# A change to a kernel

A Trainium2 kernel in raw Bass. Each change is traced through the code before it is run; then its result is given, and at the end why.

## The inputs

From the reference program:

~~~python
kernel_name = 'mk_gps_d2_gnn_r16_8a53b7'
~~~

The reference program's inputs, by name, type and shape:

~~~text
x: float32 [625, 768]
src: int32 [20000]
dst: int32 [20000]
L0_gnn_W1: float32 [768, 768]
L0_gnn_b1: float32 [768]
L0_gnn_W2: float32 [768, 768]
L0_gnn_b2: float32 [768]
L0_mix_w_map: float32 [2304, 768]
L0_mix_g_k: float32 [64]
L0_mix_b_k: float32 [64]
L0_mix_g_v: float32 [64]
L0_mix_b_v: float32 [64]
L0_mix_w_out: float32 [768, 768]
L0_mix_b_out: float32 [768]
L0_ffn_gate_w: float32 [8, 768]
L0_ffn_w1: float32 [8, 768, 192]
L0_ffn_b1: float32 [8, 192]
L0_ffn_w2: float32 [8, 192, 768]
L0_ffn_b2: float32 [8, 768]
L1_gnn_W1: float32 [1024, 768]
L1_gnn_att_src1: float32 [8, 128]
L1_gnn_att_dst1: float32 [8, 128]
L1_gnn_b1: float32 [1024]
L1_gnn_W2: float32 [768, 1024]
L1_gnn_att_src2: float32 [1, 768]
L1_gnn_att_dst2: float32 [1, 768]
L1_gnn_b2: float32 [768]
L1_mix_w_qkv: float32 [768, 2304]
L1_mix_w_proj: float32 [768, 768]
L1_mix_b_proj: float32 [768]
L1_ffn_Wr: float32 [8, 768]
L1_ffn_W1: float32 [8, 3072, 768]
L1_ffn_b1: float32 [8, 3072]
L1_ffn_W2: float32 [8, 768, 3072]
L1_ffn_b2: float32 [8, 768]
L1_ffn_sW1: float32 [3072, 768]
L1_ffn_sb1: float32 [3072]
L1_ffn_sW2: float32 [768, 3072]
L1_ffn_sb2: float32 [768]
~~~

## The kernel

This version passes the check below. Parts that the changes do not touch are left out, as marked.

~~~python
from contextlib import ExitStack
import concourse.bass as bass
from concourse import mybir
F32 = mybir.dt.float32
F32R = mybir.dt.float32r
F16 = mybir.dt.float16
BF16 = mybir.dt.bfloat16
U16 = mybir.dt.uint16
I32 = mybir.dt.int32
U32 = mybir.dt.uint32
ACT = mybir.ActivationFunctionType
ALU = mybir.AluOpType
AX_X = mybir.AxisListType.X
P = 128
T = 625
TT = (T + P - 1) // P
TP = TT * P
LAST = T - (TT - 1) * P
SIZES = [P] * (TT - 1) + [LAST]
D = 768
KD = D // P
HALF = D // 2
# ... lines 23 to 25 left out
TM = T // 2 + 1
# ... lines 27 to 33 left out
E = 8
# ... lines 35 to 41 left out
NCH = H1 // HALF
CAPS = [256, 240, 208, 176, 160, 160, 128, 128]
MAIN = 2
# ... lines 45 to 52 stand in the diff
LN_EPS = 1e-5
SLOPE = 0.2
SPANS = [(0, 320), (320, 306)]
DEPTH = 4
HOT = 7
# ... lines 58 to 60 left out
        self.semaphore, self.n, self.base = semaphore, 0, 0
    def one(self):
        self.n += 1
        return self.semaphore, 1
    def dma(self):
        self.n += 16
        return self.semaphore, 16
    def now(self):
        return self.semaphore, self.n
    def mark(self):
        self.base = self.n
    def at(self, n):
        return self.semaphore, self.base + n
# ... lines 74 to 83 left out
def parts_of_16(n):
    whole = n // 16 * 16
    return [(0, whole), (whole, n - whole)]
def tok(t):
# ... lines 88 to 97 stand in the diff
    def pair(name, shape, scope=None):
        return sb(name + "_hi", shape, F32R, scope), sb(name + "_lo", shape, F32R, scope)
    signals = {}
    def sig(name):
        if name not in signals:
            signals[name] = Signal(ctx.enter_context(nc.semaphore(name)))
        return signals[name]
    def sigs(*names):
        found = [sig(n) for n in names]
        for s in found:
            s.mark()
        return found
    def stage_end(*ended):
        for engine in (act, dve, pool, sp):
            for s in ended:
                engine.wait_ge(*s.now())
    psum = [ctx.enter_context(nc.psum_tensor(f"bank{i}", [P, 512], F32)) for i in range(8)]
    ring = Ring(pe, psum)
    dve_own, act_own, pool_own = sig("vector_own"), sig("scalar_own"), sig("pool_own")
    def own_step(instruction):
        instruction.then_inc(*dve_own.one())
        dve.wait_ge(*dve_own.now())
# ... lines 120 to 122 left out
    order = mix_order("mix0") + [(f"gnn0_w{n}", i) for n in (1, 2) for i in range(2)]
    for half in range(2):
# ... lines 125 to 150 left out
        whole = sb("packed_counts", [P, TT, TM], I32, scope)
# ... lines 152 to 170 left out
    earlier = [[k for k in range(i) if slot[k] == slot[i]] for i in range(len(order))]
    landed = [sig(f"weight_landed{i}") for i in range(DEPTH + 1)]
    w_hi, w_lo = sig("weight_hi_made"), sig("weight_lo_made")
# ... lines 174 to 206 left out
        whole_, upper_, _ = buffers(i)
# ... lines 208 to 262 left out
    bias0 = sb("bias_row", [P, D])
    expert_number = sb("expert_by_load", [P, E], I32)
    stats = sb("ln_stats", [P, TT, 2, 6])
    moments = sb("ln_moments", [P, TT, 2])
# ... lines 267 to 273 stand in the diff
    def first_pool():
        pool.memset(ident[:, :], 0.0).then_inc(*constants.one())
        pool.wait_ge(*constants.now())
        pool.affine_select(out=ident[:, :], in_=ident[:, :], compare_op=ALU.not_equal, fill=1.0,
                           base=0, pattern=[[-1, P]], channel_multiplier=1).then_inc(*constants.one())
# ... lines 279 to 286 left out
    def first_sync():
        sp.dma_start(x[:, 0:TT - 1, :], ins["x"][0:(TT - 1) * P, :].rearrange("(t p) d -> p t d", p=P)).then_inc(*x_in.dma())
        sp.wait_ge(blank.semaphore, 1)
        for a0, n in parts_of_16(LAST):
            sp.dma_start(x[a0:a0 + n, TT - 1, :], ins["x"][(TT - 1) * P + a0:(TT - 1) * P + a0 + n, :]).then_inc(*x_in.dma())
        for n, name in enumerate(("src", "dst")):
            for a0, rows in parts_of_16(EP):
                sp.dma_start(edges_i[a0:a0 + rows, n, :], ins[name][a0:a0 + rows, :]).then_inc(*edges_in_.dma())
        weights_load(DEPTH - 1)
# ... lines 296 to 306 stand in the diff
    first_scalar()
    def layer_norm(xn, *x_ready, scalar_meanwhile=None, vector_meanwhile=None):
        var, std, normed, turned, xT_hi, xT_lo = sigs("ln_variance", "ln_deviation", "ln_normed", "xT_turned", "xT_hi", "xT_lo")
# ... lines 310 to 358 left out
    row_in, row_added = sig("row_landed"), sig("row_added")
# ... lines 360 to 371 left out
    def counting_attention():
# ... lines 373 to 379 left out
        scope = ExitStack()
# ... lines 381 to 614 left out
        def vector():
# ... lines 616 to 659 left out
            def lower_halves(n):
                dve.wait_ge(*kv_ready.at((n + 1) * 2 * TT))
# ... lines 662 to 668 stand in the diff
                    for h in range(2):
                        blk = slice(h * DH, (h + 1) * DH)
                        dve.tensor_scalar(attf[blk, i, blk], head_banks[i][blk, h * DH:(h + 1) * DH], 1.0 / T, None, ALU.mult).then_inc(*heads_kept.one())
# ... lines 672 to 733 left out
        ring.banks, ring.until, ring.k = psum[0:3], ring.until[0:3], 0
# ... lines 735 to 739 left out
        ring.banks, ring.until, ring.k = psum, ring.until + [packed.now()] * 5, 0
# ... lines 741 to 744 left out
    def graph_convolutions(xT_ready):
# ... lines 746 to 749 left out
        scope = ExitStack()
# ... lines 751 to 757 left out
        h_banks, deg_banks, z_banks, y_banks = [], [], [], []
        rows = ("gnn0_b2", "mix0_b")
        row_in.mark()
        row_added.mark()
# ... lines 762 to 768 stand in the diff
# ... lines 769 to 900 left out
    numbered = sig("experts_numbered")
# ... lines 902 to 907 left out
    def over_e(ap):
        return ap.unsqueeze(2).broadcast_to([P, TT, E])
# ... lines 910 to 918 left out
        hot = sb(name + "_one_hot", [P, 2, TT, E], F32, scope)
        work = sb(name + "_work", [P, TT, E], F32, scope)
        rest = sb(name + "_rest", [P, TT, E], F32, scope)
        gates = sb(name + "_gates", [P, 2, TT, E], F32, scope)
# ... lines 923 to 972 left out
        scope = ExitStack()
        p = sb("ffn0_p", [P, TT, E], F32, scope)
        m = sb("ffn0_m", [P, 2, TT], F32, scope)
        gate, gp, gT, best, number, hot, work, rest, gates = router_memory("ffn0", scope)
# ... lines 977 to 985 left out
        logit_banks, gate_banks, hid_banks, pick_banks, y_banks, count_banks = [], [], [], [], [], []
# ... lines 987 to 1157 left out
        scope = ExitStack()
# ... lines 1159 to 1165 left out
        rows = [bias0[:, n * HALF:(n + 1) * HALF] for n in range(2)]
# ... lines 1167 to 1424 left out
    def graph_attention(xT_ready, x_ready):
# ... lines 1426 to 1441 left out
        total = sb("gat_total", [P, 2, 2, TT], F32, gat)
# ... lines 1443 to 1445 left out
        ZS, XS = 7, DEPTH
# ... lines 1447 to 1465 left out
        h_banks, turn_banks, row_banks, ex_banks, z_banks, y_banks, o_banks = [], [], [], [], [], [], []
# ... lines 1467 to 1500 left out
        def sync():
# ... lines 1502 to 1514 left out
            for n, name in enumerate(("gat_as2", "gat_ad2")):
                sp.dma_start(att2[n], spread_row(ins[name], D)).then_inc(*att_in.dma())
            sp.wait_ge(*aggregated(3))
            weights_load(c0 + 8 + DEPTH - 1)
# ... lines 1519 to 1525 stand in the diff
            pool.affine_select(out=pick_f, in_=pick_f, compare_op=ALU.not_equal, fill=1.0,
                               base=0, pattern=[[-1, 2], [0, P]], channel_multiplier=1).then_inc(*pick_filled.one())
            for t in range(TT):
                pool.tensor_scalar(edge_w[:, t, :], count[:, t, :], float(NO_EDGE), NEG, ALU.is_equal, ALU.mult).then_inc(*terms_made.one())
# ... lines 1530 to 1631 left out
                    turn_unit(N1 + i - 3, e_exp.at(N1 + i - 3 + 1))
# ... lines 1633 to 1639 stand in the diff
            def rows_turned(grp):
# ... lines 1641 to 1888 left out
    def sparse_experts(x_ready):
        c0 = place["ffn1_w1", "shared", 0]
# ... lines 1891 to 1912 stand in the diff
            sb("hidden_lo_used", [P, 2 * 3 * CAP], F32, scope)
            fifth_raw = sb("weight_raw_fifth", [P, WC], F32, scope)
        hs = pair("hidden", [P, 2, 3, TP], moe)
# ... lines 1916 to 1922 stand in the diff
        xe = [part[:, :, :].rearrange("p k n -> p (k n)")[:, 0:KD * 2 * CAP].rearrange("p (k a n) -> p k a n", k=KD, a=2) for part in xT]
        tiles_of = [[(n * P, min(P, width - n * P)) for n in range((width + P - 1) // P)] for width in CAPS]
        turns_until = [sum(2 * len(tiles) for tiles in tiles_of[:r]) for r in range(E + 1)]
        slot_bank, y_banks, yT_banks = psum[7], psum[4:8], psum[2:8]
# ... lines 1927 to 1932 left out
        ring.banks, ring.until, ring.k = psum[0:7], ring.until[0:7], 0
        scope = ExitStack()
        gate, gp, gT, best, e_number, hot, work, rest, gates = router_memory("ffn1", scope)
        logits = sb("ffn1_logits", [P, TT, E], F32, scope)
        b2p = pair("ffn1_b2", [E, D], scope)
        chosen_f = sb("chosen_f", [P, TT, E], F32, scope)
        chosen = sb("chosen", [P, TT, E], F32R, scope)
        before_f = sb("before_f", [P, P], F32, scope)
        before = sb("before", [P, P], F32R, scope)
        rank = sb("rank", [P, TT, E], F32, scope)
        total = sb("tokens_of_expert", [P, E], F32, scope)
        key = sb("expert_key", [P, E], F32, scope)
        pairs = sb("expert_pairs", [P, E, E], F32, scope)
        by_rank = sb("expert_at_rank", [P, E, E], F32, scope)
        e_rank = sb("rank_of_expert", [P, E], F32, scope)
        ids = sb("expert_by_load_f", [P, E], F32, scope)
# ... lines 1949 to 1965 stand in the diff
        logit_rows = sb("logits_of_experts", [E, TP], F32, scope)
        hot_slot = (count[:, :, :].bitcast(F16), sb("one_hot_slot", [P, TT, TP], F16, scope)[:, :, :])
        b1_pairs = hot_slot[1].rearrange("p t n -> p (t n)")[:, 0:2 * E * H1 // P * E].bitcast(F32).rearrange("p (r c e) -> p r c e", r=E, e=E)
        b1s = sb("shared_b1", [P, H1 // P], F32, scope)
        logit_banks, gate_banks, rank_banks, gb_banks, total_banks = [], [], [], [], []
# ... lines 1971 to 1977 stand in the diff
            sp.dma_start(bias0[:, :], spread_row(ins["shared_b2"], D)).then_inc(*b2_in.dma())
            sp.dma_start(b1e[:, :, :], ins["ffn1_b1"]).then_inc(*b1_in.dma())
            weights_load(c0 + 6)
            sp.wait_ge(*row_added.at(TT + 1))
            sp.dma_start(bias0[0:E, :], ins["ffn1_b2"]).then_inc(*b2_in.dma())
            weights_load(e0)
        def gather(e):
            if e >= E:
                return
# ... lines 1987 to 1992 stand in the diff
        def gpsimd():
            pool.affine_select(out=before_f[:, :], in_=ones_f[:, :], compare_op=ALU.is_ge, fill=0.0,
                               base=-1, pattern=[[1, P]], channel_multiplier=-1).then_inc(*before_filled.one())
# ... lines 1996 to 2011 stand in the diff
            gather(1)
# ... lines 2013 to 2020 stand in the diff
# ... lines 2021 to 2054 left out
            if SLOTS < step < STEPS:
                for e in [step - SLOTS - 2] if step < STEPS - 1 else [E - 2, E - 1]:
                    if e < 0:
                        continue
                    if e == 0:
                        pe.wait_ge(*number_made.at(1))
                        if slot_bank_free is not None:
                            pe.wait_ge(*slot_bank_free)
# ... lines 2063 to 2069 stand in the diff
            r = e % 2
            n, c = divmod(j, 2)
            rows = tiles_of[e][n][1]
            pe.wait_ge(*gathered[r].at(16 * sum(len(tiles_of[i]) for i in range(r, e + 1, 2))))
# ... lines 2074 to 2184 left out
        def route_scalar(step):
# ... lines 2186 to 2194 left out
            if step == TOP_TWO:
                act.wait_ge(*logits_full.at(3))
                act.activation(logits[:, :, :], logit_banks[2][:, 0:TT * E].rearrange("p (t e) -> p t e", e=E), ACT.Copy).then_inc(*logits_kept.one())
                act.wait_ge(*best_apart.at(1))
                act.activation(weights2[:, 1, :], weights2[:, 1, :], ACT.Exp).then_inc(*best_exp.one())
                act.wait_ge(*chosen_cut.at(1))
# ... lines 2201 to 2206 stand in the diff
        def turn_scalar(e, j):
            r = e % 2
# ... lines 2209 to 2214 stand in the diff
                act.wait_ge(*r_full.at(3 * NCH * (e - 1)))
            act.wait_ge(*turned.at(i + 1))
            act.activation(xe[r][:, 3 * c:3 * c + 3, 0, a0:a0 + rows],
# ... lines 2218 to 2224 stand in the diff
                upper(at(hs, ALL, r, ALL, slice(T + 1, TP)), hst[:, 0, 0:3 * (TP - T - 1)].rearrange("p (m n) -> p m n", m=3)).then_inc(*pad_hi.one())
# ... lines 2226 to 2254 left out
        def routed_scalar():
            def hidden_part(e, i):
                act.wait_ge(*r_full.at(i + 1))
                act.wait_ge(*(r_lo.at(i - 2) if i >= 3 else sh_lo.at(6 * NCH)))
                act.activation(ht[:, i % 3, 0:CAPS[e]], r_banks[i][:, 0:CAPS[e]], ACT.Identity,
                               bias=b1r[:, e, i % (3 * NCH):i % (3 * NCH) + 1]).then_inc(*r_part.one())
            def hidden_upper(e, i):
                g, m = divmod(i, 3)
# ... lines 2263 to 2268 stand in the diff
                before_ = e - 1 - ASIDE[0]
                act.wait_ge(*chunk_done.at(NCH * e))
                if before_:
                    act.wait_ge(*y_turned.at(turns_until[e - 1] - turns_until[ASIDE[0]]))
                for d in Y_OUT[c, m]:
                    act.activation(yT[:, d, 0:CAPS[e - 1]], yT_banks[d][:, 0:CAPS[e - 1]], ACT.Copy).then_inc(*y_part.one())
            def y_turn_scalar(e, j):
                n, half = divmod(j, 2)
# ... lines 2277 to 2285 stand in the diff
                    if c < NCH:
                        g = NCH * e + c
                        weight_read[place["ffn1_w1", e, c]] = r_full.at(3 * (g + 1))
# ... lines 2289 to 2294 left out
                        hidden_part(e, 3 * g + 2)
# ... lines 2296 to 2301 stand in the diff
                    for j in pieces(e + 1, c):
# ... lines 2303 to 2305 left out
                            y_turn_scalar(e - 1, j)
# ... lines 2307 to 2318 stand in the diff
                lower(at(gp, ALL, ALL, ALL), gate[:, :, :]).then_inc(*gate_lo.one())
            if step == TOP_TWO:
                dve.wait_ge(*logits_kept.at(3))
                top_two_vector(logits[:, :, :], best, e_number, hot, work, rest)
# ... lines 2323 to 2354 left out
            if step == ORDER:
# ... lines 2356 to 2361 left out
                own_step(dve.tensor_reduce(e_rank[:, :], pairs[:, :, :], AX_X, ALU.add))
                own_step(dve.tensor_tensor(by_rank[:, :, :], of_r(iota8[:, 0, :]), of_e(e_rank[:, :]), ALU.is_equal))
                own_step(dve.tensor_tensor(pairs[:, :, :], by_rank[:, :, :], of_e(iota8[:, 0, :]), ALU.mult))
                own_step(dve.tensor_reduce(ids[:, :], pairs[:, :, :], AX_X, ALU.add))
# ... lines 2366 to 2406 stand in the diff
                    dve.wait_ge(*slot_hot_used.at(e - 1))
                for t in range(TT):
                    dve.tensor_scalar(hot_slot[e % 2][:, t, :], iota_h[:, :], here_r[:, t, e:e + 1], None, ALU.is_equal).then_inc(*slot_hot.one())
            if step == STEPS - 1:
# ... lines 2411 to 2495 left out
        sync()
# ... lines 2497 to 2503 stand in the diff
        yT = sb("ffn1_y_turned", [P, KD, CAPS[ASIDE[0]]], F32, moe)
        gpsimd()
        routed_tensor()
        routed_scalar()
# ... lines 2508 to 2543 stand in the diff
                    for k in range(3):
                        end = pe.transpose(psum[c][:, k * P:(k + 1) * P], xg[:, 0, 0, (3 * c + k) * P:(3 * c + k + 1) * P], ident[:, :])
                    end.then_inc(*s_pe.one())
# ... lines 2547 to 2557 stand in the diff
                    end.then_inc(*s_pe.one())
            def scalar():
                for c in range(2):
                    act.wait_ge(*s_pe.at(c + 1))
# ... lines 2562 to 2564 left out
                for c in range(NCH):
                    for n, landed_ in enumerate((s_w0, s_w1)):
                        act.wait_ge(*landed_.at(16 * (c + 1)))
                        act.wait_ge(*s_pe.at(2 + 4 * c))
# ... lines 2569 to 2583 stand in the diff
                    lower(at(xT, ALL, slice(3 * c, 3 * c + 3), slice(0, P)), src).then_inc(*s_dve.one())
                for c in range(NCH):
                    for n in range(2):
                        dve.wait_ge(*s_act.at(2 + 8 * c + n + 1))
# ... lines 2588 to 2597 left out
        with ExitStack() as spill:
            some = nc.values_load(any_overflow[0:1, 0:1], min_val=0, max_val=1)
            with nc.If(some > 0):
                with nc.Fori(0, E) as rank_number:
                    with nc.Fori(0, EXTRA) as extra:
                        tile_number = nc.snap(rank_number * EXTRA + extra, min_val=0, max_val=E * EXTRA - 1)
                        slots = nc.snap(rank_number * TT + extra + 1, min_val=0, max_val=E * TT - 1)
# ... lines 2605 to 2642 stand in the diff
    c = w.shape[1] // n
# ... lines 2644 to 2646 left out
def kernel(**inputs):
# ... lines 2648 to 2681 left out
    arrays = {name: np.ascontiguousarray(value) for name, value in arrays.items()}
# ... lines 2683 to 2690 stand in the diff
~~~

## The check

Each version is built for the chip and then run in the instruction-level simulator with its race detector on. The run must end, and the outputs must be finite and agree with the reference within bounds. A version can fail by a data race, a semaphore race, a deadlock, NaN or inf, wrong values, a read of memory that it has not written, or a refusal by the build. The simulator fills memory that was never written with NaN and refuses most reads of bytes that still belong to an earlier tile.

## Change 1, to the kernel above

~~~diff
--- before.py
+++ after.py
@@ -45,8 +45,9 @@
 CAP = MAIN * P
 ASIDE = range(2, 6)
 assert all(2 * CAPS[r] <= 512 for r in ASIDE)
-ROWS = [sum(CAPS[:r]) for r in range(E + 1)]
 EXTRA = TT - 1
+SLOT_TILES = [P * n for n in range(TT - 1)] + [T - P]
+ROW = D + E
 NEG = -1.0e30
 NO_EDGE = 30000
 assert NE < NO_EDGE < 2 ** 15
@@ -88,10 +89,10 @@
     return slice(t * P, (t + 1) * P)
 def at(pair, *index):
     return pair[0].__getitem__(index), pair[1].__getitem__(index)
-def build(nc, ins, out, slots_dram, result_dram):
+def build(nc, ins, out, slots_dram):
     with ExitStack() as ctx:
-        program(nc, ins, out, slots_dram, result_dram, ctx)
-def program(nc, ins, out, slots_dram, result_dram, ctx):
+        program(nc, ins, out, slots_dram, ctx)
+def program(nc, ins, out, slots_dram, ctx):
     pe, act, dve, pool, sp = nc.tensor, nc.scalar, nc.vector, nc.gpsimd, nc.sync
     def sb(name, shape, dt=F32, scope=None):
         return (scope or ctx).enter_context(nc.sbuf_tensor(name, shape, dt))
@@ -267,7 +268,7 @@
     rstd = sb("ln_rstd", [P, TT])
     constants, ones_made = sig("constants_made"), sig("ones_made")
     x_in, edges_in_ = sig("x_landed"), sig("edges_landed")
-    zeroed, blank = sig("overflow_rows_zeroed"), sig("blank_made")
+    blank = sig("blank_made")
     with ExitStack() as scope:
         iota_i = sb("iota_int", [P, TP], I32, scope)
         edges_i = sb("edges_int", [EP, 2, EC], I32, scope)
@@ -296,11 +297,6 @@
     def first_scalar():
         act.wait_ge(constants.semaphore, 3)
         act.activation(ones[:, :], ones_f[:, :], ACT.Copy).then_inc(*ones_made.one())
-        act.wait_ge(blank.semaphore, 2)
-        act.wait_ge(*x_in.now())
-        act.wait_ge(*edges_in_.now())
-        act.dma_start(result_dram[ROWS[E]:ROWS[E] + E * EXTRA * P, :].rearrange("(n p) d -> p n d", p=P),
-                      bias0[:, :].unsqueeze(1).broadcast_to([P, E * EXTRA, D])).then_inc(*zeroed.dma())
     first_pool()
     first_vector()
     first_sync()
@@ -662,7 +658,7 @@
                 dve.wait_ge(*kv_hi.at(n + 1))
                 lower(at(kvp, ALL, n % KV, ALL, ALL), kv[:, n % 2, :, :]).then_inc(*kv_lo.one())
             def per_head(grp):
-                dve.wait_ge(*zeroed.now())
+                dve.wait_ge(*blank.now())
                 for pr in range(3):
                     i = 3 * grp + pr
                     dve.wait_ge(*heads_full.at(i + 1))
@@ -762,7 +758,6 @@
         def sync():
             sp.dma_start(bcol[:, :], ins["gnn0_b1"]).then_inc(*b1_in.dma())
             weights_load(c0 + 2 + DEPTH - 1)
-            sp.wait_ge(*zeroed.now())
             rows_load(rows)
             weights_load(c0 + 4 + DEPTH - 1)
         def tensor():
@@ -1519,7 +1514,7 @@
             sp.wait_ge(*scored2.at(TT + 1))
             sp.wait_ge(*h2_lo.at(TT))
             sp.wait_ge(*x_kept.at(16))
-            sp.dma_start(x[:, :, :], slots_dram.rearrange("(t p) d -> p t d", p=P)).then_inc(*x_back.dma())
+            sp.dma_start(x[:, :, :], slots_dram[:, 0:D].rearrange("(t p) d -> p t d", p=P)).then_inc(*x_back.dma())
         def gpsimd():
             pool.memset(pick_f, 0.0).then_inc(*pick_filled.one())
             pool.wait_ge(*pick_filled.now())
@@ -1633,7 +1628,7 @@
         def scalar():
             act.activation(edge_log[:, :, :], count[:, :, :], ACT.Ln).then_inc(*log_made.one())
             act.wait_ge(*x_ready)
-            act.dma_start(slots_dram.rearrange("(t p) d -> p t d", p=P), x[:, :, :]).then_inc(*x_kept.dma())
+            act.dma_start(slots_dram[:, 0:D].rearrange("(t p) d -> p t d", p=P), x[:, :, :]).then_inc(*x_kept.dma())
             act.wait_ge(*pick_filled.at(2))
             act.activation(pick[:, :, :], pick_f, ACT.Copy).then_inc(*pick_made.one())
             act.wait_ge(*b1_in.at(16))
@@ -1891,22 +1886,22 @@
         e0 = place["ffn1_w1", 0, 0]
         (xn_stored, b1_in, b1s_in, pad_made, pad_hi, pad_lo, sh_full, sh_relu, sh_hi, sh_lo, shy_full, x_added, best_apart, best_exp,
          before_filled, before_made, number_made, chosen_sum, chosen_cut, chosen_made, rank_full, rank_kept, b2_in, b2_hi, b2_lo,
-         gate_b2_full, total_full, total_kept, rows_by_rank, ordered, b1_ordered, overflow_known, rows_summed, rows_cut, rows_known, slot_hot, slot_hot_used, tokens_known, gathered0, gathered1,
-         r_full, r_part, r_sum, r_hi, r_lo, chunk_done, y_part, y_sum, y_turned, y_kept, rows_stored0, rows_stored1) = sigs(
+         gate_b2_full, total_full, total_kept, rows_by_rank, ordered, b1_ordered, overflow_known, gates_by_load, gates_stored, slot_hot, slot_hot_used, tokens_known, gathered0, gathered1,
+         r_full, r_part, r_sum, r_hi, r_lo, chunk_done, y_part, y_sum, y_turned, y_kept, rows_added0, rows_added1, row_gates_kept, out_stored) = sigs(
             "tokens_stored", "ffn1_b1_landed", "hidden_bias_landed", "pads_blank", "pads_hi", "pads_lo", "hidden_full", "hidden_acted", "hidden_hi", "hidden_lo",
             "sum_full", "sum_added", "softmax_shifted", "softmax_exp", "before_filled", "before_made", "token_number_made", "chosen_sum",
             "chosen_cut", "chosen_made", "rank_full", "rank_kept", "expert_b2_landed", "expert_b2_hi", "expert_b2_lo",
-            "gate_b2_full", "total_full", "total_kept", "row_tables_made", "experts_ordered", "ffn1_b1_ordered", "overflow_known", "rows_summed", "rows_cut", "rows_known", "one_hot_made", "one_hot_used", "tokens_known",
+            "gate_b2_full", "total_full", "total_kept", "row_tables_made", "experts_ordered", "ffn1_b1_ordered", "overflow_known", "gates_by_load", "gates_stored", "one_hot_made", "one_hot_used", "tokens_known",
             "row_back0", "row_back1", "routed_full", "routed_part", "routed_sum", "routed_hi", "routed_lo",
-            "routed_chunk_done", "att_hi", "att_lo", "heads_full", "routed_y_kept", "rows_stored0", "rows_stored1")
+            "routed_chunk_done", "att_hi", "att_lo", "heads_full", "routed_y_kept", "rows_added0", "rows_added1", "row_gates_kept", "out_stored")
         row_added.mark()
-        gathered, rows_stored = (gathered0, gathered1), (rows_stored0, rows_stored1)
+        gathered, rows_added = (gathered0, gathered1), (rows_added0, rows_added1)
         moe = ExitStack()
-        slot_row = sb("slot_row", [P, 2, TT], U32, moe)
         slot_token = sb("slot_token", [P, E, TT], U32, moe)
         overflow = sb("overflow", [P, E * EXTRA], I32, moe)
         any_overflow = sb("any_overflow", [P, 1], I32, moe)
-        weights2 = sb("gate_weights", [P, 2, TT], F32, moe)
+        row_gates = sb("row_gates", [P, E, MAIN], F32, moe)
+        beyond = sb("beyond_first_pass", [P, E, EXTRA], F32, moe)
         token_rows = sb("token_rows", [P, TT, D], F32, moe)
         with ExitStack() as scope:
             sb("hidden_hi_all", [P, 2 * 3 * TP], F32, scope)
@@ -1916,7 +1911,7 @@
         fifth.append(fifth_raw[:, :])
         hst = sb("hidden_tmp", [P, 3, 320], F32, moe)
         b1r = sb("ffn1_b1_by_load", [P, E, H1 // P], F32, moe)
-        xg = token_rows[:, 0:2 * MAIN, :].rearrange("p (r n) d -> p r n d", r=2)
+        xg = token_rows[:, :, :].rearrange("p t d -> p (t d)")[:, 0:2 * MAIN * ROW].rearrange("p (r n d) -> p r n d", r=2, d=ROW)
         hp = [part[:, :, :, :].rearrange("p r m n -> p (r m n)")[:, 0:3 * 2 * CAP].rearrange("p (m a n) -> p m a n", m=3, a=2) for part in hs]
         fifth.extend(part[:, :, :, :].rearrange("p r m n -> p (r m n)")[:, 3 * 2 * CAP:3 * 2 * CAP + WC] for part in hs)
         ht = hst[:, :, 0:CAP]
@@ -1949,17 +1944,13 @@
         total_r = sb("tokens_by_load", [P, E], F32, scope)
         full_r = sb("overflows_by_load", [P, E], F32, scope)
         cap_r = sb("capacity_by_load", [P, E], F32, scope)
-        base_r = sb("row_by_load", [P, E], F32, scope)
-        cap_e = sb("capacity_of_expert", [P, E], F32, scope)
-        base_e = sb("row_of_first", [P, E], F32, scope)
-        shift_e = sb("overflow_shift", [P, E], F32, scope)
         b1e = sb("ffn1_b1", [P, E, H1 // P], F32, scope)
         here_pairs = sb("rank_pairs", [P, TT, E, E], F32, scope)
         here_r = sb("rank_or_none_by_load", [P, TT, E], F32, scope)
-        row_e = sb("row_of_expert", [P, TT, E], F32, scope)
-        picked = sb("picked_row", [P, 2, TT, E], F32, scope)
-        row_f = sb("picked_row_f", [P, 2, TT], F32, scope)
-        over = sb("beyond_first_pass", [P, TT, E], F32, scope)
+        weights2 = sb("gate_weights", [P, 2, TT], F32, scope)
+        number_f = sb("token_number_f", [P, TT], F32, scope)
+        gates_r = sb("gates_by_load", [P, TT, E], F32, scope)
+        elsewhere = sb("not_chosen", [P, TT, E], F32, scope)
         here = sb("rank_or_none", [P, TT, E], F32, scope)
         number_i = sb("token_number_int", [P, TT], I32, scope)
         number = sb("token_number", [P, TT], F16, scope)
@@ -1971,7 +1962,7 @@
         sh_banks, shy_banks, turn_banks, r_banks, y_row_banks = [], [], [], [], []
         def pieces(e, c):
             return [c - 1] if e < E and 1 <= c <= 2 * len(tiles_of[e]) else []
-        LOGITS, TOP_TWO, RANK, SHARED_B2, B2, ORDER, GATE_B2, PLACES, SLOTS, STEPS = 1, 2, 6, 7, 8, 9, 10, 15, 16, 25
+        LOGITS, TOP_TWO, RANK, SHARED_B2, B2, ORDER, GATE_B2, SLOTS, STEPS = 1, 2, 6, 7, 8, 9, 10, 16, 25
         def sync():
             sp.dma_start(gate[:, :, :], ins["ffn1_gate"]).then_inc(*gate_in.dma())
             sp.dma_start(b1s[:, :], ins["shared_b1"]).then_inc(*b1s_in.dma())
@@ -1987,6 +1978,7 @@
             r = e % 2
             if e >= 2:
                 pool.wait_ge(*turned.at(turns_until[e - 1]))
+                pool.wait_ge(*row_gates_kept.at(turns_until[e - 1] // 2))
             for n, (_, rows) in enumerate(tiles_of[e]):
                 pool.indirect_dma_start(xg[0:rows, r, n, :], None, slots_dram[:, :],
                                         bass.IndirectOffsetOnAxis(ap=slot_token[0:rows, e, n:n + 1], axis=0)).then_inc(*gathered[r].dma())
@@ -1996,16 +1988,20 @@
             pool.iota(number_i[:, :], [[P, TT]], base=0, channel_multiplier=1).then_inc(*pool_own.one())
             pool.wait_ge(*pool_own.now())
             pool.tensor_copy(number[:, :], number_i[:, :]).then_inc(*number_made.one())
+            pool.tensor_copy(number_f[:, :], number_i[:, :]).then_inc(*number_made.one())
+            pool.memset(beyond[:, :, :], 1.0).then_inc(*rows_by_rank.one())
+            pool.wait_ge(*rows_by_rank.now())
+            pool.affine_select(out=beyond[:, :, EXTRA - 1], in_=beyond[:, :, EXTRA - 1], compare_op=ALU.is_ge, fill=0.0,
+                               base=SLOT_TILES[EXTRA] - EXTRA * P, pattern=[[0, E]], channel_multiplier=1).then_inc(*rows_by_rank.one())
             for r in range(E):
                 pool.memset(cap_r[:, r:r + 1], float(CAPS[r])).then_inc(*rows_by_rank.one())
-                pool.memset(base_r[:, r:r + 1], float(ROWS[r])).then_inc(*rows_by_rank.one())
+                pool.affine_select(out=beyond[:, r, 0:1], in_=beyond[:, r, 0:1], compare_op=ALU.is_ge, fill=0.0,
+                                   base=P - CAPS[r], pattern=[[0, 1]], channel_multiplier=1).then_inc(*rows_by_rank.one())
             pool.wait_ge(*chosen_sum.at(1))
             pool.affine_select(out=chosen_f[:, TT - 1, :], in_=chosen_f[:, TT - 1, :], compare_op=ALU.is_ge,
                                fill=0.0, base=LAST - 1, pattern=[[0, E]], channel_multiplier=-1).then_inc(*chosen_cut.one())
-            pool.wait_ge(*rows_summed.at(2))
-            pool.affine_select(out=row_f[:, :, TT - 1], in_=row_f[:, :, TT - 1], compare_op=ALU.is_ge,
-                               fill=0.0, base=LAST - 1, pattern=[[0, 2]], channel_multiplier=-1).then_inc(*rows_cut.one())
             pool.wait_ge(*xn_stored.at(16))
+            pool.wait_ge(*gates_stored.at(16))
             pool.wait_ge(*xn_turned)
             pool.wait_ge(*tokens_known.at(1))
             gather(0)
@@ -2013,8 +2009,13 @@
             for e in range(E):
                 gather(e + 2)
                 pool.wait_ge(*y_kept.at(turns_until[e + 1]))
-                for n, (a0, rows) in enumerate(tiles_of[e]):
-                    pool.dma_start(result_dram[ROWS[e] + a0:ROWS[e] + a0 + rows, :], yt[0:rows, e % 2, n, :]).then_inc(*rows_stored[e % 2].dma())
+                if e == 0:
+                    pool.wait_ge(*out_stored.at(16 * (TT - 1 + len(parts_of_16(LAST)))))
+                else:
+                    pool.wait_ge(*rows_added[(e - 1) % 2].now())
+                for n, (_, rows) in enumerate(tiles_of[e]):
+                    pool.indirect_dma_start(out[:, :], bass.IndirectOffsetOnAxis(ap=slot_token[0:rows, e, n:n + 1], axis=0),
+                                            yt[0:rows, e % 2, n, :], None, compute_op=ALU.add).then_inc(*rows_added[e % 2].dma())
         def route_tensor(step):
             if step == LOGITS:
                 pe.wait_ge(*gate_lo.at(1))
@@ -2063,7 +2064,7 @@
                     pe.wait_ge(*slot_hot.at(TT * (e + 1)))
                     for st in range(TT):
                         for t in range(TT):
-                            end = pe.matmul(slot_bank[:, e * TT + st:e * TT + st + 1], hot_slot[e % 2][:, t, tok(st)],
+                            end = pe.matmul(slot_bank[:, e * TT + st:e * TT + st + 1], hot_slot[e % 2][:, t, SLOT_TILES[st]:SLOT_TILES[st] + P],
                                             number[:, t:t + 1], start=(t == 0), stop=(t == TT - 1))
                     end.then_inc(*slot_hot_used.one())
         def turn_tensor(e, j):
@@ -2201,6 +2202,9 @@
                 act.activation(chosen[:, :, :], chosen_f[:, :, :], ACT.Copy).then_inc(*chosen_made.one())
             if step == RANK:
                 gates_scalar(gT, gate_banks)
+            if step == SLOTS + 1:
+                act.wait_ge(*gates_by_load.at(1))
+                act.dma_start(slots_dram[:, D:ROW].rearrange("(t p) e -> p t e", p=P), gates_r[:, :, :]).then_inc(*gates_stored.dma())
             if step == B2:
                 act.wait_ge(*b2_in.at(32))
                 upper(at(b2p, ALL, ALL), bias0[0:E, :]).then_inc(*b2_hi.one())
@@ -2209,6 +2213,9 @@
             n, c = divmod(j, 2)
             a0, rows = tiles_of[e][n]
             i = turns_until[e] + j
+            if c == 0:
+                act.wait_ge(*gathered[r].at(16 * sum(len(tiles_of[k]) for k in range(r, e + 1, 2))))
+                act.activation(row_gates[0:rows, e, n:n + 1], xg[0:rows, r, n, D + e:D + e + 1], ACT.Copy).then_inc(*row_gates_kept.one())
             if e < 2:
                 act.wait_ge(*sh_full.at(6 * NCH))
             else:
@@ -2218,7 +2225,7 @@
                            turn_banks[i][:, 0:3 * P].rearrange("p (k n) -> p k n", k=3)[:, :, 0:rows], ACT.Copy).then_inc(*xe_hi.one())
         def shared_scalar():
             act.wait_ge(*xn_ready)
-            act.dma_start(slots_dram.rearrange("(t p) d -> p t d", p=P), token_rows[:, :, :]).then_inc(*xn_stored.dma())
+            act.dma_start(slots_dram[:, 0:D].rearrange("(t p) d -> p t d", p=P), token_rows[:, :, :]).then_inc(*xn_stored.dma())
             act.wait_ge(*b1s_in.at(16))
             act.wait_ge(*pad_made.at(1))
             for r in range(2):
@@ -2263,6 +2270,12 @@
                 act.wait_ge(*r_sum.at(i + 1))
                 act.wait_ge(*(chunk_done.at(g - 1) if g >= 2 else shy_full.at(2 * TT * (NCH - 1 + g))))
                 act.activation(hp[g % 2][:, m, 0, 0:CAPS[e]], ht[:, i % 3, 0:CAPS[e]], ACT.Relu).then_inc(*r_hi.one())
+            def x_to_out():
+                act.wait_ge(*x_added.at(2 * TT * NCH))
+                act.wait_ge(*row_added.now())
+                for t in range(TT):
+                    for a0, n in parts_of_16(LAST) if t == TT - 1 else [(0, P)]:
+                        act.dma_start(out[t * P + a0:t * P + a0 + n, :], x[a0:a0 + n, t, :]).then_inc(*out_stored.dma())
             def y_out(e, c, m):
                 if e - 1 not in ASIDE or (c, m) not in Y_OUT:
                     return
@@ -2277,9 +2290,11 @@
                 rows = tiles_of[e][n][1]
                 i = turns_until[e] - turns_until[ASIDE[0]] + j
                 if j == 0:
-                    act.wait_ge(*rows_stored[e % 2].at(16 * sum(len(tiles_of[i]) for i in range(e % 2, e, 2))))
+                    act.wait_ge(*rows_added[e % 2].at(16 * sum(len(tiles_of[i]) for i in range(e % 2, e, 2))))
                 act.wait_ge(*y_turned.at(i + 1))
-                act.activation(yt[0:rows, e % 2, n, half * HALF:(half + 1) * HALF], y_row_banks[i][0:rows, 0:HALF], ACT.Copy).then_inc(*y_kept.one())
+                act.wait_ge(*row_gates_kept.at(turns_until[e + 1] // 2))
+                act.activation(yt[0:rows, e % 2, n, half * HALF:(half + 1) * HALF], y_row_banks[i][0:rows, 0:HALF], ACT.Copy,
+                               scale=row_gates[0:rows, e, n:n + 1]).then_inc(*y_kept.one())
             act.wait_ge(*b1_ordered.at(1))
             for e in range(E):
                 for c in range(NCH + 1):
@@ -2296,6 +2311,8 @@
                         y_out(e, c, 2)
                         hidden_upper(e, 3 * g + 1)
                         hidden_upper(e, 3 * g + 2)
+                    if e == 0 and c == 0:
+                        x_to_out()
                     if c > 0:
                         weight_read[place["ffn1_w2", e, c - 1]] = chunk_done.at(NCH * e + c)
                         weights_hi(place["ffn1_w2", e, c - 1])
@@ -2307,12 +2324,13 @@
                 if e in ASIDE:
                     continue
                 act.wait_ge(*chunk_done.at(NCH * (e + 1)))
+                act.wait_ge(*row_gates_kept.at(turns_until[e + 1] // 2))
                 if e >= 2:
-                    act.wait_ge(*rows_stored[e % 2].at(16 * sum(len(tiles_of[i]) for i in range(e % 2, e, 2))))
+                    act.wait_ge(*rows_added[e % 2].at(16 * sum(len(tiles_of[i]) for i in range(e % 2, e, 2))))
                 for n, (_, rows) in enumerate(tiles_of[e]):
                     for half in range(2):
                         act.activation(yt[0:rows, e % 2, n, half * HALF:(half + 1) * HALF], y_banks[2 * n + half][0:rows, 0:HALF],
-                                       ACT.Copy).then_inc(*y_kept.one())
+                                       ACT.Copy, scale=row_gates[0:rows, e, n:n + 1]).then_inc(*y_kept.one())
         def route_vector(step):
             if step == 0:
                 dve.wait_ge(*gate_hi.at(1))
@@ -2366,41 +2384,30 @@
                 dve.tensor_copy(expert_number[:, :], ids[:, :]).then_inc(*ordered.one())
                 own_step(dve.tensor_tensor(pairs[:, :, :], by_rank[:, :, :], of_e(total[:, :]), ALU.mult))
                 own_step(dve.tensor_reduce(total_r[:, :], pairs[:, :, :], AX_X, ALU.add))
-                dve.wait_ge(*rows_by_rank.at(2 * E))
+                dve.wait_ge(*rows_by_rank.at(2 + 2 * E))
                 own_step(dve.tensor_tensor(full_r[:, :], total_r[:, :], cap_r[:, :], ALU.is_gt))
                 tiles = overflow[:, :].rearrange("p (e n) -> p e n", n=EXTRA)
                 for n in range(EXTRA):
                     dve.scalar_tensor_tensor(tiles[:, :, n], total_r[:, :], float((n + 1) * P), full_r[:, :], ALU.is_gt, ALU.mult).then_inc(*overflow_known.one())
                 dve.tensor_reduce(any_overflow[:, :], full_r[:, :], AX_X, ALU.max).then_inc(*overflow_known.one())
-                for table, mine in ((cap_r, cap_e), (base_r, base_e)):
-                    own_step(dve.tensor_tensor(pairs[:, :, :], swapped, of_e(table[:, :]), ALU.mult))
-                    own_step(dve.tensor_reduce(mine[:, :], pairs[:, :, :], AX_X, ALU.add))
-                own_step(dve.scalar_tensor_tensor(shift_e[:, :], e_rank[:, :], float(EXTRA * P), base_e[:, :], ALU.mult, ALU.subtract))
-                own_step(dve.tensor_scalar(shift_e[:, :], shift_e[:, :], float(ROWS[E] - P), None, ALU.add))
                 dve.wait_ge(*b1_in.at(16))
                 own_step(dve.tensor_tensor(b1_pairs, by_rank[:, :, :].unsqueeze(2).broadcast_to([P, E, H1 // P, E]),
                                            b1e[:, :, :].rearrange("p e c -> p c e").unsqueeze(1).broadcast_to([P, E, H1 // P, E]), ALU.mult))
                 dve.tensor_reduce(b1r[:, :, :], b1_pairs, AX_X, ALU.add).then_inc(*b1_ordered.one())
-            if step == PLACES:
-                over_t = lambda ap: ap.unsqueeze(1).broadcast_to([P, TT, E])
-                dve.wait_ge(*row_added.now())
-                own_step(dve.tensor_tensor(over[:, :, :], rank[:, :, :], over_t(cap_e[:, :]), ALU.is_ge))
-                own_step(dve.tensor_tensor(over[:, :, :], over[:, :, :], over_t(shift_e[:, :]), ALU.mult))
-                own_step(dve.tensor_tensor(row_e[:, :, :], rank[:, :, :], over_t(base_e[:, :]), ALU.add))
-                own_step(dve.tensor_tensor(row_e[:, :, :], row_e[:, :, :], over[:, :, :], ALU.add))
-                for k in range(2):
-                    own_step(dve.tensor_tensor(picked[:, k, :, :], hot[:, k, :, :], row_e[:, :, :], ALU.mult))
-                    dve.tensor_reduce(row_f[:, k, :], picked[:, k, :, :], AX_X, ALU.add).then_inc(*rows_summed.one())
-                dve.wait_ge(*rows_cut.at(1))
-                dve.tensor_copy(slot_row[:, :, :], row_f[:, :, :]).then_inc(*rows_known.one())
             if step == SLOTS:
                 dve.wait_ge(*chosen_cut.at(1))
-                own_step(dve.tensor_scalar(here[:, :, :], rank[:, :, :], 1.0, None, ALU.add))
-                own_step(dve.tensor_tensor(here[:, :, :], here[:, :, :], chosen_f[:, :, :], ALU.mult))
-                own_step(dve.tensor_scalar(here[:, :, :], here[:, :, :], -1.0, None, ALU.add))
-                own_step(dve.tensor_tensor(here_pairs[:, :, :, :], here[:, :, :].unsqueeze(2).broadcast_to([P, TT, E, E]),
-                                           by_rank[:, :, :].unsqueeze(1).broadcast_to([P, TT, E, E]), ALU.mult))
-                own_step(dve.tensor_reduce(here_r[:, :, :], here_pairs[:, :, :, :], AX_X, ALU.add))
+                dve.wait_ge(*number_made.at(2))
+                dve.wait_ge(*row_added.now())
+                own_step(dve.tensor_scalar(elsewhere[:, :, :], chosen_f[:, :, :], -1.0, 1.0, ALU.mult, ALU.add))
+                own_step(dve.tensor_tensor(here[:, :, :], total[:, :].unsqueeze(1).broadcast_to([P, TT, E]), over_e(number_f[:, :]), ALU.add))
+                own_step(dve.scalar_tensor_tensor(here[:, :, :], rank[:, :, :], -2.0, here[:, :, :], ALU.mult, ALU.add))
+                own_step(dve.tensor_tensor(here[:, :, :], here[:, :, :], elsewhere[:, :, :], ALU.mult))
+                own_step(dve.tensor_tensor(here[:, :, :], here[:, :, :], rank[:, :, :], ALU.add))
+                for of_expert, by_load in ((gates[:, 0, :, :], gates_r), (here[:, :, :], here_r)):
+                    own_step(dve.tensor_tensor(here_pairs[:, :, :, :], of_expert.unsqueeze(2).broadcast_to([P, TT, E, E]),
+                                               by_rank[:, :, :].unsqueeze(1).broadcast_to([P, TT, E, E]), ALU.mult))
+                    dve.tensor_reduce(by_load[:, :, :], here_pairs[:, :, :, :], AX_X, ALU.add).then_inc(*gates_by_load.one())
+                    dve.wait_ge(*gates_by_load.now())
             if SLOTS <= step < SLOTS + E:
                 e = step - SLOTS
                 if e >= 2:
@@ -2497,7 +2504,7 @@
         y_banks_free = ring.until[4:7]
         ring.banks, ring.until, ring.k = psum[0:4], ring.until[0:4], 0
         act.wait_ge(*tokens_known.at(1))
-        act.wait_ge(*rows_known.at(1))
+        act.wait_ge(*gates_stored.at(16))
         act.wait_ge(*b1_ordered.at(1))
         scope.close()
         yt = sb("ffn1_y", [P, 2, 2, D], F32, moe)
@@ -2508,36 +2515,39 @@
         routed_vector()
         weights_load(len(order))
         stage_end(chunk_done, y_kept, r_lo, xe_lo, x_added, w_lo)
-        for ended in (overflow_known, rows_known, y_kept, r_lo, w_lo):
+        for ended in (overflow_known, y_kept, r_lo, w_lo):
             pe.wait_ge(*ended.now())
-        for s in rows_stored:
+        for s in rows_added:
             pool.wait_ge(*s.now())
         names = ("spill_pe", "spill_act", "spill_dve", "spill_gather", "spill_bias", "spill_w0", "spill_w1", "spill_store")
         spill_sigs = sigs(*names)
         numbers = [s.semaphore.num for s in spill_sigs]
         assert numbers == list(range(numbers[0], numbers[0] + len(numbers)))
         s_pe, s_act, s_dve, s_gather, s_bias, s_w0, s_w1, s_store = spill_sigs
-        extra_rows = result_dram[ROWS[E]:ROWS[E] + E * EXTRA * P, :].rearrange("(n p) d -> n p d", p=P)
         h_spilt = hp[0][:, :, 0, :], hp[0][:, :, 1, :]
         every_token = slot_token[:, :, :].rearrange("p e n -> p (e n)")
-        def overflow_tile(e, slots, i):
+        beyond_flat = beyond[:, :, :].rearrange("p e n -> p (e n)")
+        def overflow_tile(e, place_, slots, i):
             index = sb("spill_index", [P, 1], U32, spill)
+            row_gate = sb("spill_row_gate", [P, 1], F32, spill)
             bias = sb("spill_b1", [P, H1 // P], F32, spill)
             def sync():
                 sp.dma_start(bias[:, :].unsqueeze(1), ins["ffn1_b1"][:, bass.ds(e, 1), :]).then_inc(*s_bias.dma())
                 for c in range(NCH):
-                    sp.wait_ge(*(s_pe.at(2 + 4 * c) if c else s_dve.at(3)))
+                    sp.wait_ge(*(s_pe.at(2 + 4 * c) if c else s_dve.at(4)))
                     sp.dma_start(raw[:, 0:1, :], ins["ffn1_w1"][bass.ds(e * NCH + c, 1), :, :].rearrange("a p n -> p a n")).then_inc(*s_w0.dma())
                     sp.dma_start(raw[:, 1:2, :], ins["ffn1_w2"][bass.ds(e * NCH + c, 1), :, :].rearrange("a p n -> p a n")).then_inc(*s_w1.dma())
-                sp.wait_ge(*s_act.at(2 + 8 * NCH + 2))
-                sp.dma_start(extra_rows[bass.ds(i, 1), :, :].rearrange("a p d -> p a d"), yt[:, 0, 0:1, :]).then_inc(*s_store.dma())
-                sp.wait_ge(*s_store.at(16))
             def gpsimd():
                 pool.wait_ge(*s_dve.at(1))
                 pool.indirect_dma_start(xg[:, 0, 0, :], None, slots_dram[:, :],
                                         bass.IndirectOffsetOnAxis(ap=index[:, :], axis=0)).then_inc(*s_gather.dma())
                 pool.wait_ge(*s_gather.at(16))
-                pool.dma_reset(range(s_gather.semaphore.num, s_gather.semaphore.num + 1))
+                pool.wait_ge(*s_act.at(2 + 8 * NCH + 2))
+                pool.indirect_dma_start(out[:, :], bass.IndirectOffsetOnAxis(ap=index[:, :], axis=0), yt[:, 0, 0, :], None,
+                                        compute_op=ALU.add).then_inc(*s_store.dma())
+                pool.wait_ge(*s_store.at(16))
+                for s in (s_gather, s_store):
+                    pool.dma_reset(range(s.semaphore.num, s.semaphore.num + 1))
             def tensor():
                 pe.wait_ge(*s_gather.at(16))
                 for c in range(2):
@@ -2547,11 +2557,11 @@
                 for c in range(NCH):
                     w1 = [w_[:, 0, :].rearrange("p (k n) -> p k n", k=KD) for w_ in (whi, wlo)]
                     w2 = [w_[:, 1, :].rearrange("p (k n) -> p k n", k=3) for w_ in (whi, wlo)]
-                    pe.wait_ge(*s_dve.at(3 + 5 * c + 2))
+                    pe.wait_ge(*s_dve.at(4 + 5 * c + 2))
                     for m in range(3):
                         product(psum[m][:, 0:P], [(at(w1, ALL, k, slice(m * P, (m + 1) * P)), at(xT, ALL, k, slice(0, P)))
                                                   for k in range(KD)]).then_inc(*s_pe.one())
-                    pe.wait_ge(*s_dve.at(3 + 5 * (c + 1)))
+                    pe.wait_ge(*s_dve.at(4 + 5 * (c + 1)))
                     for half in range(2):
                         end = product(y_banks[half][:, 0:HALF], [(at(h_spilt, ALL, k, slice(0, P)), at(w2, ALL, k, slice(half * HALF, (half + 1) * HALF)))
                                                                  for k in range(3)], first=(c == 0), last=(c == NCH - 1))
@@ -2569,15 +2579,19 @@
                         act.activation(whi[:, n, :], raw[:, n, :], ACT.Copy).then_inc(*s_act.one())
                     for m in range(3):
                         act.wait_ge(*s_pe.at(2 + 4 * c + m + 1))
-                        act.wait_ge(*s_dve.at(3 + 5 * c + 2 + m))
+                        act.wait_ge(*s_dve.at(4 + 5 * c + 2 + m))
                         act.activation(ht[:, 0, 0:P], psum[m][:, 0:P], ACT.Relu, bias=bias[:, 3 * c + m:3 * c + m + 1]).then_inc(*s_act.one())
                         act.wait_ge(*s_act.now())
                         upper(at(h_spilt, ALL, m, slice(0, P)), ht[:, 0, 0:P]).then_inc(*s_act.one())
                 act.wait_ge(*s_pe.at(2 + 4 * NCH))
+                act.wait_ge(*s_dve.at(2))
                 for half in range(2):
-                    act.activation(yt[:, 0, 0, half * HALF:(half + 1) * HALF], y_banks[half][:, 0:HALF], ACT.Copy).then_inc(*s_act.one())
+                    act.activation(yt[:, 0, 0, half * HALF:(half + 1) * HALF], y_banks[half][:, 0:HALF], ACT.Copy,
+                                   scale=row_gate[:, :]).then_inc(*s_act.one())
             def vector():
                 dve.tensor_copy(index[:, :], every_token[:, bass.ds(slots, 1)]).then_inc(*s_dve.one())
+                dve.wait_ge(*s_gather.at(16))
+                dve.tensor_tensor(row_gate[:, :], xg[:, 0, 0, D:ROW][:, bass.ds(place_, 1)], beyond_flat[:, bass.ds(i, 1)], ALU.mult).then_inc(*s_dve.one())
                 for c in range(2):
                     dve.wait_ge(*s_act.at(c + 1))
                     src = psum[c][:, 0:3 * P].rearrange("p (k n) -> p k n", k=3)
@@ -2605,38 +2619,14 @@
                         used = nc.values_load(overflow[0:1, bass.ds(tile_number, 1)], min_val=0, max_val=1)
                         with nc.If(used > 0):
                             number_of_expert = nc.values_load(expert_number[0:1, bass.ds(rank_number, 1)], min_val=0, max_val=E - 1)
-                            overflow_tile(number_of_expert, slots, tile_number)
-        (combined, o_stored, back0, back1, back2, back3) = sigs("rows_combined", "out_stored", "row_back0", "row_back1", "row_back2", "row_back3")
-        row_back = (back0, back1, back2, back3)
-        rows_of = [(t, k) for t in range(TT) for k in range(2)]
-        def combine_gpsimd():
-            for s in rows_stored:
-                pool.wait_ge(*s.now())
-            for i, (t, k) in enumerate(rows_of):
-                if i >= 4:
-                    pool.wait_ge(*combined.at(i - 3))
-                pool.indirect_dma_start(token_rows[:, i % 4, :], None, result_dram[:, :],
-                                        bass.IndirectOffsetOnAxis(ap=slot_row[:, k, t:t + 1], axis=0)).then_inc(*row_back[i % 4].dma())
-        def combine_vector():
-            for i, (t, k) in enumerate(rows_of):
-                dve.wait_ge(*row_back[i % 4].at(16 * (i // 4 + 1)))
-                if k == 1:
-                    dve.wait_ge(*combined.now())
-                dve.scalar_tensor_tensor(x[:, t, :], token_rows[:, i % 4, :], weights2[:, k, t:t + 1], x[:, t, :],
-                                         ALU.mult, ALU.add).then_inc(*combined.one())
-        def combine_sync():
-            for i, (t, k) in enumerate(rows_of):
-                if k == 1:
-                    sp.wait_ge(*combined.at(i + 1))
-                    for a0, n in parts_of_16(LAST) if t == TT - 1 else [(0, P)]:
-                        sp.dma_start(out[t * P + a0:t * P + a0 + n, :], x[a0:a0 + n, t, :]).then_inc(*o_stored.dma())
-            sp.wait_ge(*o_stored.now())
+                            overflow_tile(number_of_expert, rank_number, slots, tile_number)
+        def ended():
+            sp.wait_ge(*out_stored.now())
             sp.wait_ge(*xn_stored.now())
-            for s in rows_stored:
+            sp.wait_ge(*gates_stored.now())
+            for s in rows_added:
                 sp.wait_ge(*s.now())
-        combine_gpsimd()
-        combine_vector()
-        combine_sync()
+        ended()
         moe.close()
     sparse_experts(x_ready)
 def _columns(w, n, k=KD):
@@ -2683,8 +2673,7 @@
     aps = {name: nc.dram_tensor("in_" + name, value.shape, mybir.dt.from_np(value.dtype), kind="ExternalInput").ap()
            for name, value in arrays.items()}
     out = nc.dram_tensor("out", (T, D), F32, kind="ExternalOutput").ap()
-    slots = nc.dram_tensor("tokens_normed", (TP, D), F32, kind="Internal").ap()
-    result = nc.dram_tensor("expert_rows", (ROWS[E] + E * EXTRA * P, D), F32, kind="Internal").ap()
-    build(nc, aps, out, slots, result)
+    slots = nc.dram_tensor("tokens_normed", (TP, ROW), F32, kind="Internal").ap()
+    build(nc, aps, out, slots)
     run = run_bass_kernel_spmd(nc, [{"in_" + name: value for name, value in arrays.items()}], core_ids=[0])
     return run.results[0]["out"]
~~~

### Trace

1. The diff in order.
- Constants: `ROWS` goes; `SLOT_TILES` and `ROW = D + E` come. T=625 and TT=5 give SLOT_TILES = [0,128,256,384,497], ROW=776, EXTRA=4.
- `result_dram` and `zeroed` go; `per_head` waits on `blank.now()`; sync before `rows_load` loses its wait.
- The graph_attention DMAs use `slots_dram[:, 0:D]`.
- sparse_experts: new signals, `row_gates`, `beyond`, a wider `xg`; `weights2` moves into `scope`; `number_f`, `gates_r`, `elsewhere` are new; PLACES goes.
- `gather` gains a wait; Pool builds `beyond` and scatter-adds into `out`.
- PE slices by SLOT_TILES; ACT stores gates, keeps row gates, writes x to `out`, scales y.
- DVE makes `here` a permutation.
- Spill: counts shift by one, Pool scatter-adds, the combine goes.

2. Removed `zeroed`. It implied blank >= 2, x landed and edges landed. `per_head` waits for every blank increment built so far, at least as many as before. Could `rows_load` overwrite `bias0` before its blanking? In weight order mix0 precedes gnn0; the `heads_kept` writes on DVE follow the blank wait, and the mix0 projection follows those. The first_vector lines are left out; no printed line shows a gap. ACT no longer waits for x and edges itself. Its layer-norm input lines are left out, though `layer_norm` takes `*x_ready`, and its work follows variance from DVE.

3. `here`. For an unchosen token: (total + number - 2·rank)·1 + rank = total + number - rank. For a chosen token it is rank. Unchosen tokens therefore occupy total, total+1, and so on, without collision. A pad token (625..639, `chosen_f` cut to 0) has rank = total, so it lands on its own number, 625 or above. Slots 0..624 hold real tokens, each once.

4. Slot matmul: the last tile reads columns 497:625, within TP=640, at an F16 element boundary (994 bytes). `slot_token` is then always <= 624, which is inside `out` with 625 rows. No index repeats within one scatter, which matters because the Trainium skill's DMA page says duplicate destinations lose an addend.

5. `beyond`. For n=3, base = 497 - 512 = -15 keeps p >= 15, which is slot 512 up. Slots 497..511 belong to tile n=2 (384..511). For n=0, base = 128 - CAPS[r]: 256 keeps none, 160 keeps p >= 32, 128 keeps all. Each overflow slot counts once. The Pool counts are memset 1, cut 2, then 2·8, and DVE waits `2 + 2 * E` = 18. The memset is waited before the in-place selects, and the columns 3 and 0 are distinct.

6. `number_made` now receives two Pool increments: PE waits at(1) for `number`, the first, and DVE at(2) for `number_f`. Both come from one engine in order.

7. Gate columns. DVE writes `gates_r` in the first trip, increments `gates_by_load`, and waits before reusing `here_pairs`. ACT waits at(1), then its DMA writes columns 768..775. `xn_stored` writes columns 0..767, so the two are disjoint. Pool waits both at 16 before `gather(0)`. Is `gates[:, 0, :, :]` the sum over both choices? The writing lines are left out; the verdict cannot rest on them. In layout, `gates_r` is by load rank, as are `slot_token[:, e]` and `D + e`.

8. `xg`: 4·776 = 3104 <= 5·768 = 3840 elements, so it fits. Transposes read only columns below 768. `gather(2)` waits `turned` and `row_gates_kept.at(turns_until[1] // 2)` = 4//2 = 2, the two tiles of expert 0. `gather(7)` waits turns_until[6]//2 = 12 tiles, experts 0..5. ACT makes one increment per tile at c == 0, so the counts agree.

9. Could the added `gathered` wait in `turn_scalar` stall ACT? Its next `turned` wait already requires PE to have passed the same gathered count. It adds no new dependency. The DMA of gates is issued at step 17, before any of this, and needs only DVE work.

10. `x_to_out` is built at e=0, c=0 and issues 4 + 2 DMAs (parts 112 and 1), 96 increments. Pool waits 16·(4+2) = 96. Before them ACT waits `x_added.at(2 * TT * NCH)` and `row_added.now()`. The shared `shy_full` total is also 2·TT·NCH (the g=1 wait in `hidden_upper`). Where DVE adds the last chunk is left out; it needs shared products, not routed ACT work after this point. Nothing printed changes x afterwards.

11. Scatter-adds. Expert 0 follows 96. Expert e waits `rows_added[(e-1) % 2].now()`; increments are created in this same loop, so now() includes all tiles of e-1. Hence a token chosen twice is not updated by two in-flight accumulates, which the Trainium skill's DMA page warns would lose one. The two tiles of one expert are in flight together, but their slots 0..127 and 128..CAPS-1 name different tokens; actual rows are disjoint by step 3. A detector that took the whole of `out` per DMA would object, but no line shows such behaviour.

12. `yt` reuse: for e=2, ACT waits 16·2 on `rows_added[0]`. For e=7 the sum over 1,3,5 is 2+2+2 = 6 tiles, 96. In the loop Pool needs, besides what `gather(e + 2)` waits for, `y_kept` of e and the previous scatter, or for e = 0 the 96 of `out_stored`. No cycle is formed.

13. Row gates as scale: `row_gates[0:rows, e, n:n+1]` is [P,1] fp32, legal for ACT. The same-engine read is covered by `row_gates_kept.at(turns_until[e + 1] // 2)`. The product is gate·y, and an unchosen filler has gate 0 and finite y.

14. Scope life: `weights2` is used only in routing once the combine is gone. The DMA source `gates_r` is freed after ACT waits `gates_stored.at(16)`, and ACT is what writes `yt`. Memory: moe grows by 64+128-40-40 = 112 bytes; scope changes by 40+20+160+160-808 = -428. The growth is small and the total cannot be formed.

15. Spill: DVE increments index 1, row gate 2, lowers 3 and 4, then five per chunk. Waits `4 + 5 * c + 2`, `4 + 5 * (c + 1)`, and sp's at(4) all match. The row gate waits `s_gather` 16, and ACT waits s_dve 2 before scaling. The Pool scatter follows `s_act.at(2 + 8 * NCH + 2)` and is itself awaited; before the loop Pool waits all `rows_added`. The resets come after PE and DVE passed the gather, since the ACT total depends on both. `place_` is the rank and `i` is rank·4+extra, matching `beyond_flat`.

16. End: sp waits `out_stored`, both `rows_added`, `gates_stored`. The spill store is awaited inside the loop.

17. Weighing. No fault is found. The riskiest access is the accumulate into `out`; it is closed by the 96 wait, by `rows_added[(e - 1) % 2].now()` and by the permutation in `here`. The remaining doubts are `gates[:, 0]` and the treatment of two concurrent scatters within one expert. The forecast is that the version passes.

Verdict before the run: it passes the check (chance of passing: 74 in 100).

### Result

The version passed the check. It also gave the right result on a Trainium2 chip.

## Why change 1 passed

A near version failed with a data race:

~~~text
RaceCondition: Single-core race (core 0)
READ(out) without proper synchronization with prior op WRITE(out) that updates out_stored to 16, but this READ only waited on out_stored >= 0. Both are SDMA packets (numbered per (queue, engine) ring, over the whole run, in the order their producers registered them): prior is packets on HWDGE queue of Activation (qActDynamicHW) engines 0,1,2,3,4,5,6,7,8,9,10,11,12,13,14,15 (#3 on engine 0); current is packet #6 on SWDGE queue 0 (qPoolDynamic) engine 0: different DMA queues, and nothing but a waited semaphore orders packets across queues. Remedy: wait the earlier DMA's semaphore before issuing  [cut]
[cut]
~~~

From that version to this one:

~~~diff
--- before.py
+++ after.py
@@ -2011,5 +2011,5 @@
                 pool.wait_ge(*y_kept.at(turns_until[e + 1]))
                 if e == 0:
-                    pool.wait_ge(*out_stored.now())
+                    pool.wait_ge(*out_stored.at(16 * (TT - 1 + len(parts_of_16(LAST)))))
                 else:
                     pool.wait_ge(*rows_added[(e - 1) % 2].now())
~~~

`out` is now written twice. ACT stores x through `act.dma_start(out[t * P + a0:t * P + a0 + n, :], x[a0:a0 + n, t, :])`, and Pool then adds to those rows with `compute_op=ALU.add`, which reads `out` before writing it. The two sit on different DMA queues. The message says that only a waited semaphore orders packets across queues, and the Trainium skill's DMA page says the same of dependent and accumulating DMAs.

The wait in front of expert 0 holds the order. With T = 625 the last tile has 113 rows, `parts_of_16(LAST)` gives two parts, and TT - 1 = 4 whole tiles make six stores: 16 · 6 = 96.

The near version wrote `out_stored.now()`. `now()` returns the count at build time. `gpsimd()` is called before `routed_scalar()`, which holds `x_to_out`, so the count was still 0. The message shows this: the read "only waited on out_stored >= 0" against a store that updates `out_stored` to 16.

`rows_added[(e - 1) % 2].now()` is sound in the same loop because the previous trip has already counted expert e-1's scatters.

The trace in hindsight. The forecast was right. Steps 10 and 11 decided it: six stores, 96 increments, Pool waiting for 96, then one expert's adds behind the previous expert's. Step 11 explained why `now()` works for `rows_added`; the trace did not say that it would give 0 for `out_stored`, whose increments are built later. The recount confirms 18 Pool increments, 3104 of 3840 elements, 12 tiles for the last gather, and +112 and -428 bytes. The pass settles for the checker the doubts about `gates[:, 0, :, :]` and about two scatters of one expert in flight; the right result on the chip supports both. Step 2 rested partly on the left-out vector lines, step 7 on the left-out gate lines, and step 10 on the left-out place of the last x addition.

To carry over. When one queue's accumulating DMA follows another queue's plain stores to the same DRAM rows, check that its wait equals the full count of those stores. Where the wait uses a build-time counter such as `now()`, check that the code that counts the stores is built before it.
